# A change to a kernel

A Trainium2 kernel in Tile for eight cores. Each change is traced through the code before it is run; then its result is given, and at the end why.

## The inputs

From the reference program:

~~~python
kernel_name = 'mk_macaron_d1_jaxref_r8_ae141d'
_drawn_inputs = setup_float32
def setup_float32(seed: int=0):
    np.random.seed(seed)
    _w = jnp.asarray
    def _L0_attn_setup():
        import jax, jax.numpy as jnp
        import numpy as np
        B, T, D, H, R = (4, 512, 128, 16, 32)
        DH = D // H
        key = jax.random.key(0)
        ks = jax.random.split(key, 5)
        s = 0.02
        return {'x': jax.random.normal(ks[0], (B, T, D), dtype=jnp.float32), 'Wq': jax.random.normal(ks[1], (D, D), dtype=jnp.float32) * s, 'bq': jnp.zeros((D,), dtype=jnp.float32), 'Wd': jax.random.normal(ks[2], (D, R), dtype=jnp.float32) * s, 'bd': jnp.zeros((R,), dtype=jnp.float32), 'Wu': jax.random.normal(ks[3], (R, 2 * D), dtype=jnp.float32) * s, 'bu': jnp.zeros((2 * D,), dtype=jnp.float32), 'Wo': jax.random.normal(ks[4], (D, D), dtype=jnp.float32) * s, 'bo': jnp.zeros((D,), dtype=jnp.float32)}
    _L0_attn_in = _L0_attn_setup()
    def _L0_ffn_setup():
        import jax, jax.numpy as jnp
        import numpy as np
        D_MODEL = 128
        D_FF = 512
        NUM_EXPERTS = 8
        TOP_K = 2
        BATCH = 4
        SEQ = 256
        key = jax.random.key(0)
        ks = jax.random.split(key, 8)
        s = 0.02
        x = jax.random.normal(ks[0], (BATCH, SEQ, D_MODEL), dtype=jnp.float32)
        router_w = jax.random.normal(ks[1], (D_MODEL, NUM_EXPERTS), dtype=jnp.float32) * s
        router_b = jnp.zeros((NUM_EXPERTS,), dtype=jnp.float32)
        W1 = jax.random.normal(ks[2], (NUM_EXPERTS, D_MODEL, D_FF), dtype=jnp.float32) * s
        b1 = jnp.zeros((NUM_EXPERTS, D_FF), dtype=jnp.float32)
        W2 = jax.random.normal(ks[3], (NUM_EXPERTS, D_FF, D_MODEL), dtype=jnp.float32) * s
        b2 = jnp.zeros((NUM_EXPERTS, D_MODEL), dtype=jnp.float32)
        return {'x': x, 'router_w': router_w, 'router_b': router_b, 'W1': W1, 'b1': b1, 'W2': W2, 'b2': b2}
    _L0_ffn_in = _L0_ffn_setup()
    _d = {'L0_attn_x': _L0_attn_in['x'], 'L0_attn_Wq': _L0_attn_in['Wq'], 'L0_attn_bq': _L0_attn_in['bq'], 'L0_attn_Wd': _L0_attn_in['Wd'], 'L0_attn_bd': _L0_attn_in['bd'], 'L0_attn_Wu': _L0_attn_in['Wu'], 'L0_attn_bu': _L0_attn_in['bu'], 'L0_attn_Wo': _L0_attn_in['Wo'], 'L0_attn_bo': _L0_attn_in['bo'], 'L0_ffn_router_w': _L0_ffn_in['router_w'], 'L0_ffn_router_b': _L0_ffn_in['router_b'], 'L0_ffn_W1': _L0_ffn_in['W1'], 'L0_ffn_b1': _L0_ffn_in['b1'], 'L0_ffn_W2': _L0_ffn_in['W2'], 'L0_ffn_b2': _L0_ffn_in['b2']}
    _x0 = _d['L0_attn_x']
    _d['L0_attn_x'] = jax.random.normal(jax.random.fold_in(jax.random.key(0), 1), (16, 256, 128), dtype=_x0.dtype)
    del _x0
    return _d
def setup_float32(seed=0):
    import zlib
    import numpy as np
    out = dict(_drawn_inputs(seed))
    spreads = {'L0_attn_bq': (0.0, 2.0),
     'L0_attn_bd': (0.0, 0.8),
     'L0_attn_bu': (0.0, 0.314),
     'L0_attn_bo': (0.0, 0.1),
     'L0_ffn_router_b': (0.0, 0.1),
     'L0_ffn_b1': (0.0, 0.372),
     'L0_ffn_b2': (0.0, 0.1)}
    factors = {'L0_attn_Wq': 22.752, 'L0_attn_Wd': 8.0, 'L0_attn_Wu': 8.0}
    for name, (base, spread) in spreads.items():
        noise = np.random.default_rng([zlib.crc32(name.encode()), seed]).standard_normal(out[name].shape)
        drawn = base * np.exp(spread * noise) if base else spread * noise
        out[name] = jnp.asarray(drawn.astype(out[name].dtype))
    for name, factor in factors.items():
        out[name] = (out[name] * factor).astype(out[name].dtype)
    return out
def setup_inputs():
    return {k: jnp.asarray(v).astype(jnp.bfloat16) for k, v in setup_float32(0).items()}
~~~

## The kernel

This version passes the check below. Lines that stand in the diff are not repeated here, as marked.

~~~python
import ml_dtypes
import numpy as np
import concourse.tile as tile
from concourse import bass, mybir
from concourse.libnrt import (
    PhysicalAddress,
    get_dma_mask_from_physical,
    logical_to_physical_core_id,
)
N_CORES = 8
BF = mybir.dt.bfloat16
F32 = mybir.dt.float32
ACTF = mybir.ActivationFunctionType
ALU = mybir.AluOpType
AX = mybir.AxisListType
E = 8
D = 128
FF = 512
H = 16
# ... lines 20 to 28 stand in the diff
    fold[127, :] = -1.0
    fold[:, 127] = 0.0
    iota = np.tile(np.arange(8, dtype=np.float32), (128, 4))
    mask = np.kron(np.eye(16, dtype=np.float32), np.ones((8, 8), np.float32))
    bf = ml_dtypes.bfloat16
    return np.concatenate([ident, fold, iota], axis=1).astype(bf), mask.astype(bf)
def kernel(tc: tile.TileContext, ins: dict, outs: list) -> None:
    nc = tc.nc
    out = outs[0]
    x = ins["L0_attn_x"]
    W1, b1 = ins["L0_ffn_W1"], ins["L0_ffn_b1"]
    W2, b2 = ins["L0_ffn_W2"], ins["L0_ffn_b2"]
    pools = []
    def pool(name, bufs, **kw):
        p = tc.tile_pool(name=name, bufs=bufs, **kw)
# ... lines 44 to 52 stand in the diff
    warm = cst.tile([128, 512], BF, name="warm")
    nc.vector.memset(warm[:], 0.0)
    eps_ln = cst.tile([128, 1], F32, name="eps_ln")
# ... lines 56 to 61 stand in the diff
    xin = [cst.tile([128, TJ, D], BF, name=f"xin{b}") for b in range(NB)]
    ctab = cst.tile([128, 2 * 128 + 32], BF, name="ctab")
    maskt = cst.tile([128, 128], BF, name="maskt")
    w1raw = [cst.tile([128, 2, FF], BF, name=f"w1raw{i}") for i in range(4)]
    w1f = cst.tile([128, E, FF], BF, name="w1f")
    w2 = [cst.tile([128, 2, 4, D], BF, name=f"w2_{i}") for i in range(4)]
    rwr = cst.tile([128, E], BF, name="rwr")
    rwf = cst.tile([128, E], BF, name="rwf")
    b2s = cst.tile([E, D], BF, name="b2s")
    b2h = cst.tile([E, D], BF, name="b2h")
    wqr = cst.tile([128, D], BF, name="wqr")
    wqf = cst.tile([128, D], BF, name="wqf")
    wdr = cst.tile([128, R], BF, name="wdr")
    wdT = cst.tile([R + 1, 128], BF, name="wdT")
    wur = cst.tile([R + 1, 2 * D], BF, name="wur")
    wkv = cst.tile([128, 2, D], BF, name="wkv")
    wor = cst.tile([128, D], BF, name="wor")
    bob = cst.tile([128, D], BF, name="bob")
    c1, c2 = _consts()
    cd1 = nc.inline_tensor(c1, name="ctab_const")
    cd2 = nc.inline_tensor(c2, name="mask_const")
    def row(ap):
        return ap.rearrange("(o n) -> o n", o=1)
    def load_x(b):
        nc.sync.dma_start(out=xin[b][:], in_=x[b].rearrange("(p j) d -> p j d", j=TJ))
    def load_w1(i):
        nc.sync.dma_start(out=w1raw[i][:], in_=W1[2 * i : 2 * i + 2].rearrange("e k f -> k e f"))
    def load_w2(i):
        nc.sync.dma_start(
            out=w2[i][:], in_=W2[2 * i : 2 * i + 2].rearrange("e (p c) d -> p e c d", c=4)
        )
# ... lines 93 to 101 stand in the diff
    load_w1(2)
    load_w1(3)
    load_w2(2)
    load_w2(3)
    xh = {}
    for key in ("a0", "a1", "b0", "b1", "c0", "c1"):
        xh[key] = cst.tile([128, TJ, D], BF, name=f"xh_{key}")
        nc.gpsimd.memset(xh[key][:, :, 127:128], 1.0)
    vt = []
    for b in range(NB):
        vt.append(cst.tile([128, TJ, D + 1], BF, name=f"vt{b}"))
# ... lines 113 to 119 stand in the diff
    nc.gpsimd.dma_start(out=wur[0:R, :], in_=ins["L0_attn_Wu"][:])
    nc.gpsimd.dma_start(out=wur[R : R + 1, :], in_=row(ins["L0_attn_bu"][:]))
    nc.gpsimd.dma_start(out=wqr[:], in_=ins["L0_attn_Wq"][:])
    nc.gpsimd.dma_start(out=wqf[127:128, :], in_=row(ins["L0_attn_bq"][:]))
# ... lines 124 to 324 stand in the diff
                rank = arm.logical % N_CORES
                me = arm.pa.phys
                root = logical_to_physical_core_id(arm.logical - rank, arm.node_id_4, trn_type="TRN2")
                if rank != 0:
                    pa = PhysicalAddress.from_phys(root, node_id=arm.node_id_4)
                    cc.remote_dma(
                        every[:, rank, b, :],
                        ob[b][:].rearrange("p j d -> p (j d)"),
                        remote_sem=cc.sems[b],
                        pid=pa.pnc,
                        routing_id=pa.rid,
                        dma_engine_mask=get_dma_mask_from_physical(me, root),
                    )
                else:
                    if b == 0:
                        cc.wait_entry_barrier(synchronizes=[every[:]])
                    n = sum(
                        bin(
                            get_dma_mask_from_physical(
                                logical_to_physical_core_id(arm.logical + r, arm.node_id_4, trn_type="TRN2"), root
                            )
                        ).count("1")
                        for r in range(1, N_CORES)
                    )
                    cc.wait_inc(cc.sems[b], n, acquire=[every[:]])
            ov = out[:].rearrange("(r b) (p j) d -> b p r (j d)", b=NB, j=TJ)[b]
            nc.sync.dma_start(out=ov[:, 0:1, :], in_=ob[b][:].rearrange("p j d -> p (j d)").unsqueeze(1))
            nc.sync.dma_start(out=ov[:, 1:, :], in_=every[:, 1:, b, :])
    for p in reversed(pools):
        p.__exit__(None, None, None)
~~~

## The check

Each version is built for the chip and then run in the instruction-level simulator with its race detector on. The run must end, and the outputs must be finite and agree with the reference within bounds. A version can fail by a data race, a semaphore race, a deadlock, NaN or inf, wrong values, a read of memory that it has not written, or a refusal by the build. The simulator fills memory that was never written with NaN and refuses most reads of bytes that still belong to an earlier tile. Tile gives a tile its slot at its first write; tiles of one tag take their slots in the order in which the code first writes them, while other ready work may be reordered; a deadlock over slots is found when the kernel is built.

## Change 1, to the kernel above

~~~diff
--- before.py
+++ after.py
@@ -20,9 +20,77 @@
 NB = 2
 TJ = 2
 R = 32
-N_WARM = 9
+N_WARM = 8
 def input_shard_spec():
     return {"L0_attn_x": (("core_a", "core_b", "hbm"), None, None)}
+PE, ACT, DVE, POOL = "pe", "act", "dve", "pool"
+def _lat(a, b):
+    if a is None:
+        return 0
+    if a == b:
+        return 0 if a == PE else 127
+    return 195 if PE in (a, b) else 140
+class _Op:
+    __slots__ = ("opts", "fn", "deps", "prio", "take", "free", "end", "eng", "at")
+    def __init__(self, opts, fn, deps, prio, take, free, at):
+        self.opts, self.fn, self.deps, self.prio = opts, fn, deps, prio
+        self.take, self.free, self.at = take, free, at
+        self.end = self.eng = None
+class _Plan:
+    def __init__(self, slots):
+        self.ops = []
+        self.slots = {k: [0] * n for k, n in slots.items()}
+    def add(self, opts, fn, deps=(), prio=0, take=None, free=None, at=0):
+        if isinstance(opts, tuple):
+            opts = [opts]
+        op = _Op(opts, fn, [d for d in deps if d is not None], prio, take, free or [], at)
+        self.ops.append(op)
+        return op
+    def order(self):
+        left = list(self.ops)
+        t = dict.fromkeys((PE, ACT, DVE, POOL), 0)
+        pending = {}
+        for op in self.ops:
+            for k in op.free:
+                pending[k] = pending.get(k, 0) + 1
+        last = dict.fromkeys(pending, 0)
+        owner = {}
+        out = []
+        while left:
+            best = None
+            for op in left:
+                if any(d.end is None for d in op.deps):
+                    continue
+                lo = op.at
+                if op.take:
+                    free = self.slots[op.take[0]]
+                    if not free:
+                        continue
+                    lo = max(lo, min(free))
+                for eng, dur in op.opts:
+                    r = lo
+                    for d in op.deps:
+                        r = max(r, d.end + _lat(d.eng, eng))
+                    st = max(r, t[eng])
+                    key = (st + dur - min(o[1] for o in op.opts) + op.prio, op.prio)
+                    if best is None or key < best[0]:
+                        best = (key, op, eng, st, dur)
+            _, op, eng, st, dur = best
+            left.remove(op)
+            op.eng, op.end = eng, st + dur
+            t[eng] = op.end
+            if op.take:
+                f = self.slots[op.take[0]]
+                f.remove(min(f))
+                owner[op.take[1]] = op.take[0]
+            for k in op.free:
+                last[k] = max(last[k], op.end + 200)
+                pending[k] -= 1
+                if pending[k] == 0:
+                    self.slots[owner[k]].append(last[k])
+            out.append((st, len(out), op))
+        out.sort(key=lambda v: v[:2])
+        return [v[2] for v in out]
 def _consts():
     ident = np.eye(128, dtype=np.float32)
     fold = np.eye(128, dtype=np.float32)
@@ -44,9 +112,8 @@
         pools.append(p)
         return p.__enter__()
     cst = pool("cst", 1)
-    work = pool("work", 2)
-    hp = pool("hp", 4)
-    psh = pool("psh", 2, space=bass.MemoryType.PSUM)
+    hp = pool("hp", 32)
+    psh = pool("psh", 4, space=bass.MemoryType.PSUM)
     psy = pool("psy", 2, space=bass.MemoryType.PSUM)
     psm = pool("psm", 2, space=bass.MemoryType.PSUM)
     nc.scalar.preload_act_table_set("natural_log_exp_and_others")
@@ -56,6 +123,8 @@
     eps_z = cst.tile([128, 1], F32, name="eps_z")
     nc.vector.memset(eps_ln[:], 1e-5)
     nc.vector.memset(eps_z[:], 1e-6)
+    mhalf = cst.tile([128, 1], F32, name='mhalf')
+    nc.vector.memset(mhalf[:], -0.5)
     for _ in range(N_WARM):
         pw = psm.tile([128, 512], F32, name="ps_m")
         nc.tensor.matmul(pw[:], lhsT=warm[:, 0:128], rhs=warm[:], start=True, stop=True)
@@ -93,9 +162,10 @@
     load_x(0)
     nc.scalar.dma_start(out=ctab[:], in_=cd1[:])
     load_w1(0)
+    nc.scalar.dma_start(out=rwr[:], in_=ins["L0_ffn_router_w"][:])
+    nc.scalar.dma_start(out=rwf[127:128, :], in_=row(ins["L0_ffn_router_b"][:]))
     nc.scalar.dma_start(out=w1f[127:128, :, :].rearrange("o e f -> o (e f)"), in_=row(b1[:].rearrange("e f -> (e f)")))
     load_w2(0)
-    nc.scalar.dma_start(out=rwr[:], in_=ins["L0_ffn_router_w"][:])
     load_w1(1)
     load_x(1)
     load_w2(1)
@@ -113,7 +183,8 @@
         nc.gpsimd.memset(vt[b][:, :, 128:129], 1.0)
     nc.gpsimd.memset(wdT[R : R + 1, :], 0.0)
     nc.gpsimd.memset(wdT[R : R + 1, 127:128], 1.0)
-    nc.gpsimd.dma_start(out=rwf[127:128, :], in_=row(ins["L0_ffn_router_b"][:]))
+    every = cst.tile([128, N_CORES, NB, TJ * D], BF, name="every")
+    nc.gpsimd.memset(every[:], 0.0)
     nc.gpsimd.dma_start(out=b2s[:], in_=b2[:])
     nc.gpsimd.dma_start(out=wdr[:], in_=ins["L0_attn_Wd"][:])
     nc.gpsimd.dma_start(out=wdT[0:R, 127:128], in_=ins["L0_attn_bd"][:].rearrange("(n o) -> n o", o=1))
@@ -124,201 +195,368 @@
     nc.gpsimd.dma_start(out=maskt[:], in_=cd2[:])
     nc.gpsimd.dma_start(out=wor[:], in_=ins["L0_attn_Wo"][:])
     nc.gpsimd.dma_start(out=bob[:], in_=row(ins["L0_attn_bo"][:]).broadcast_to([128, D]))
-    every = cst.tile([128, N_CORES, NB, TJ * D], BF, name="every")
-    nc.gpsimd.memset(every[:], 0.0)
     ident = ctab[:, 0:128]
     fold = ctab[:, 128:256]
     iota = ctab[:, 256:288]
     mask = maskt[:]
-    def fold_w1(e):
-        ps = psm.tile([128, 512], F32, name="ps_m")
-        nc.tensor.matmul(ps[:], lhsT=fold, rhs=w1raw[e // 2][:, e % 2, :], start=True, stop=True)
-        if e % 2 == 0:
-            nc.scalar.copy(out=w1f[0:127, e, :], in_=ps[0:127, :])
+    plan = _Plan({"h": 4, "y": 2, "m": 2})
+    T = {}
+    def new(key, p, shape, dt, **kw):
+        T[key] = p.tile(shape, dt, name="_".join(str(k) for k in key), **kw)
+        return T[key]
+    def psmall(key, shape, dt):
+        T[key] = psm.tile(shape, dt, name="_".join(str(k) for k in key), tag="ps_m")
+        return T[key]
+    def copy(eng, out_, in_):
+        if eng == ACT:
+            nc.scalar.copy(out=out_, in_=in_)
         else:
-            nc.vector.tensor_copy(out=w1f[0:127, e, :], in_=ps[0:127, :])
-    def fold_router():
-        ps = psm.tile([128, E], F32, name="ps_rw", tag="ps_m")
-        nc.tensor.matmul(ps[:], lhsT=fold, rhs=rwr[:], start=True, stop=True)
-        nc.vector.tensor_copy(out=rwf[0:127, :], in_=ps[0:127, :])
-    def fold_attn1():
-        ps = psm.tile([128, 128], F32, name="ps_f1", tag="ps_m")
-        nc.tensor.matmul(ps[:], lhsT=fold, rhs=wqr[:], start=True, stop=True)
-        nc.scalar.copy(out=wqf[0:127, :], in_=ps[0:127, :])
-        ps = psm.tile([R, 128], F32, name="ps_f2", tag="ps_m")
-        nc.tensor.matmul(ps[:], lhsT=wdr[:], rhs=fold, start=True, stop=True)
-        nc.scalar.copy(out=wdT[0:R, 0:127], in_=ps[:, 0:127])
-    def fold_attn2():
-        ps = psm.tile([128, 256], F32, name="ps_f3", tag="ps_m")
-        nc.tensor.matmul(ps[:], lhsT=wdT[:], rhs=wur[:], start=True, stop=True)
-        nc.vector.tensor_copy(
-            out=wkv[:].rearrange("p t (h d) -> p t h d", h=H), in_=ps[:].rearrange("p (h t d) -> p t h d", h=H, t=2)
-        )
-    def layernorm(src, key):
-        st = work.tile([128, TJ, 6], F32, name="st")
-        mv = work.tile([128, TJ, 2], F32, name="mv")
+            nc.vector.tensor_copy(out=out_, in_=in_)
+    def mm(n):
+        return int(n * 0.5)
+    fold_ops = {}
+    def fold_w1(e, prio, at):
+        def f1(_):
+            ps = psmall(("fw", e), [128, 512], F32)
+            nc.tensor.matmul(ps[:], lhsT=fold, rhs=w1raw[e // 2][:, e % 2, :], start=True, stop=True)
+        m = plan.add((PE, mm(512)), f1, prio=prio, take=("m", ("fw", e)), at=at)
+        fold_ops[e] = plan.add(
+            [(ACT, 478), (DVE, 598)],
+            lambda eng: copy(eng, w1f[0:127, e, :], T["fw", e][0:127, :]),
+            [m], prio, free=[("fw", e)],
+        )
+    def small_fold(key, n, emit, evac, cost, prio, at, deps=()):
+        m = plan.add((PE, mm(n)), emit, deps, prio, take=("m", (key,)), at=at)
+        return plan.add([(ACT, cost), (DVE, cost + 20)], evac, [m], prio, free=[(key,)])
+    def fold_router(prio, at):
+        def f(_):
+            ps = psmall(("fr",), [128, E], F32)
+            nc.tensor.matmul(ps[:], lhsT=fold, rhs=rwr[:], start=True, stop=True)
+        return small_fold("fr", 128, f, lambda eng: copy(eng, rwf[0:127, :], T[("fr",)][0:127, :]), 100, prio, at)
+    def fold_attn(prio, at):
+        def f1(_):
+            ps = psmall(("fq",), [128, 128], F32)
+            nc.tensor.matmul(ps[:], lhsT=fold, rhs=wqr[:], start=True, stop=True)
+        def f2(_):
+            ps = psmall(("fd",), [R, 128], F32)
+            nc.tensor.matmul(ps[:], lhsT=wdr[:], rhs=fold, start=True, stop=True)
+        def f3(_):
+            ps = psmall(("fkv",), [128, 256], F32)
+            nc.tensor.matmul(ps[:], lhsT=wdT[:], rhs=wur[:], start=True, stop=True)
+        a = small_fold("fq", 128, f1, lambda eng: copy(eng, wqf[0:127, :], T[("fq",)][0:127, :]), 180, prio, at)
+        b = small_fold("fd", 128, f2, lambda eng: copy(eng, wdT[0:R, 0:127], T[("fd",)][:, 0:127]), 180, prio, at)
+        c = small_fold(
+            "fkv", 256, f3,
+            lambda eng: copy(
+                eng, wkv[:].rearrange("p t (h d) -> p t h d", h=H),
+                T[("fkv",)][:].rearrange("p (h t d) -> p t h d", h=H, t=2),
+            ), 300, prio, at, [b],
+        )
+        return [a, c]
+    def layernorm(u, src, sdeps, prio, at=0, first=False):
+        st = cst.tile([128, TJ, 6], F32, name=f"st{u}")
+        mv = cst.tile([128, TJ, 2], F32, name=f"mv{u}")
+        lnv = cst.tile([128, TJ, 1], F32, name=f"lnv{u}")
+        rstd = cst.tile([128, TJ, 1], F32, name=f"rstd{u}")
+        xT = cst.tile([128, TJ * 128], BF, name=f"xT{u}")
+        t = xh[u]
+        T["xT", u] = xT
+        ag = []
+        sts = [
+            plan.add((DVE, 202), lambda _, j=j: nc.vector.bn_stats(out=st[:, j, :], in_=src()[:, j, :]), [sdeps[j]], prio, at=at)
+            for j in range(TJ)
+        ]
         for j in range(TJ):
-            nc.vector.bn_stats(out=st[:, j, :], in_=src[:, j, :])
-            nc.vector.bn_aggr(out=mv[:, j, :], in_=st[:, j, :])
-        lnv = work.tile([128, TJ, 1], F32, name="lnv")
-        rstd = work.tile([128, TJ, 1], F32, name="rstd")
-        nc.scalar.activation(out=lnv[:], in_=mv[:, :, 1:2], func=ACTF.Ln, bias=eps_ln[:])
-        nc.scalar.activation(out=rstd[:], in_=lnv[:], func=ACTF.Exp, scale=-0.5)
-        t = xh[key]
-        ps = psm.tile([128, TJ * 128], BF, name="ps_t", tag="ps_m")
+            ag.append(
+                plan.add((DVE, 75), lambda _, j=j: nc.vector.bn_aggr(out=mv[:, j, :], in_=st[:, j, :]), [sts[j]], prio)
+            )
+        if first:
+            a = plan.add(
+                (ACT, 188),
+                lambda _: nc.scalar.activation(out=lnv[:], in_=mv[:, :, 1:2], func=ACTF.Ln, bias=eps_ln[:]), ag, prio,
+            )
+            a = plan.add(
+                (ACT, 95), lambda _: nc.scalar.activation(out=rstd[:], in_=lnv[:], func=ACTF.Exp, scale=-0.5), [a], prio
+            )
+        else:
+            a = plan.add(
+                (POOL, 130),
+                lambda _: nc.gpsimd.tensor_tensor(
+                    out=lnv[:], in0=mv[:, :, 1:2], in1=eps_ln[:].unsqueeze(1).broadcast_to([128, TJ, 1]), op=ALU.add
+                ), ag, prio,
+            )
+            a = plan.add(
+                (POOL, 130),
+                lambda _: nc.gpsimd.tensor_tensor(
+                    out=rstd[:], in0=lnv[:], in1=mhalf[:].unsqueeze(1).broadcast_to([128, TJ, 1]), op=ALU.pow
+                ), [a], prio,
+            )
+        tr = []
+        def trans(j):
+            if j == 0:
+                psmall(("pt", u), [128, TJ * 128], BF)
+            nc.tensor.transpose(T["pt", u][:, j * 128 : (j + 1) * 128], t[:, j, :], ident)
         for j in range(TJ):
-            eng = nc.vector if j == 0 else nc.gpsimd
-            eng.tensor_scalar(
-                out=t[:, j, 0:127], in0=src[:, j, 0:127], scalar1=mv[:, j, 0:1], scalar2=rstd[:, j, :],
-                op0=ALU.subtract, op1=ALU.mult,
-            )
-            nc.tensor.transpose(ps[:, j * 128 : (j + 1) * 128], t[:, j, :], ident)
-        xT = work.tile([128, TJ * 128], BF, name="xT", bufs=3)
-        nc.vector.tensor_copy(out=xT[:], in_=ps[:])
-        return xT
-    def route(src, xT):
-        ps = psm.tile([128, TJ, E], F32, name="ps_r", tag="ps_m")
+            ap = plan.add(
+                (DVE, 256),
+                lambda _, j=j: nc.vector.tensor_scalar(
+                    out=t[:, j, 0:127], in0=src()[:, j, 0:127], scalar1=mv[:, j, 0:1], scalar2=rstd[:, j, :],
+                    op0=ALU.subtract, op1=ALU.mult,
+                ), [a], prio,
+            )
+            tr.append(
+                plan.add((PE, mm(128)), lambda _, j=j: trans(j), [ap] + tr, prio, take=("m", ("pt", u)) if j == 0 else None)
+            )
+        return plan.add(
+            [(DVE, 198), (ACT, 264)], lambda eng: copy(eng, xT[:], T["pt", u][:]), tr, prio, free=[("pt", u)]
+        )
+    def route(u, src, x_op, extra, prio):
+        xT = T["xT", u]
+        def t_(n, shape, dt=F32):
+            return cst.tile(shape, dt, name=f"{n}{u}")
+        lg, mx = t_("lg", [128, TJ, E]), t_("mx", [128, TJ, 8])
+        ix = t_("ix", [128, TJ, 8], mybir.dt.uint32)
+        d, ex, den = t_("gd", [128, TJ, 1]), t_("gex", [128, TJ, 1]), t_("gden", [128, TJ, 1])
+        g, idf = t_("gg", [128, TJ, 2]), t_("idf", [128, TJ, 2])
+        oh, c = t_("oh", [128, TJ, 2, E]), t_("c", [128, TJ, E])
+        cb, cT = t_("cb", [128, TJ, E], BF), t_("cT", [E, TJ * 128], BF)
+        acc = t_("acc", [128, TJ, D])
+        T["c", u], T["acc", u] = c, acc
+        V = nc.vector
+        def logits(_):
+            ps = psmall(("pr", u), [128, TJ, E], F32)
+            for j in range(TJ):
+                nc.tensor.matmul(ps[:, j, :], lhsT=xT[:, j * 128 : (j + 1) * 128], rhs=rwf[:], start=True, stop=True)
+        o = plan.add((PE, 130), logits, [x_op, extra], prio, take=("m", ("pr", u)))
+        o = plan.add((DVE, 81), lambda _: V.tensor_copy(out=lg[:], in_=T["pr", u][:]), [o], prio, free=[("pr", u)])
+        mo = [plan.add((DVE, 77), lambda _, j=j: V.max(out=mx[:, j, :], in_=lg[:, j, :]), [o], prio) for j in range(TJ)]
+        od = plan.add(
+            (DVE, 71), lambda _: V.tensor_tensor(out=d[:], in0=mx[:, :, 1:2], in1=mx[:, :, 0:1], op=ALU.subtract), mo, prio
+        )
+        oe = plan.add((ACT, 95), lambda _: nc.scalar.activation(out=ex[:], in_=d[:], func=ACTF.Exp), [od], prio)
+        io = [
+            plan.add((DVE, 77), lambda _, j=j: V.max_index(out=ix[:, j, :], in_max=mx[:, j, :], in_values=lg[:, j, :]), [mo[j]], prio)
+            for j in range(TJ)
+        ]
+        o1 = plan.add((DVE, 71), lambda _: V.tensor_copy(out=idf[:], in_=ix[:, :, 0:2]), io, prio)
+        o1 = plan.add(
+            (DVE, 102),
+            lambda _: V.tensor_tensor(
+                out=oh[:], in0=iota.rearrange("p (j k e) -> p j k e", j=TJ, k=2),
+                in1=idf[:].unsqueeze(3).broadcast_to([128, TJ, 2, E]), op=ALU.is_equal,
+            ), [o1], prio,
+        )
+        o2 = plan.add(
+            (DVE, 70), lambda _: V.tensor_scalar(out=den[:], in0=ex[:], scalar1=1.0, scalar2=None, op0=ALU.add), [oe], prio
+        )
+        o2 = plan.add((DVE, 81), lambda _: V.reciprocal(out=g[:, :, 0:1], in_=den[:]), [o2], prio)
+        o2 = plan.add(
+            (DVE, 71), lambda _: V.tensor_tensor(out=g[:, :, 1:2], in0=g[:, :, 0:1], in1=ex[:], op=ALU.mult), [o2], prio
+        )
+        o2 = plan.add(
+            (DVE, 102),
+            lambda _: V.tensor_tensor(
+                out=oh[:], in0=oh[:], in1=g[:].unsqueeze(3).broadcast_to([128, TJ, 2, E]), op=ALU.mult
+            ), [o1, o2], prio,
+        )
+        oc = plan.add(
+            (DVE, 85), lambda _: V.tensor_tensor(out=c[:], in0=oh[:, :, 0, :], in1=oh[:, :, 1, :], op=ALU.add), [o2], prio
+        )
+        o = plan.add((POOL, 136), lambda _: nc.gpsimd.tensor_copy(out=cb[:], in_=c[:]), [oc], prio)
+        def tr(_):
+            ps = psmall(("pc", u), [E, TJ * 128], BF)
+            for j in range(TJ):
+                nc.tensor.transpose(ps[:, j * 128 : (j + 1) * 128], cb[:, j, :], ident)
+        def b2mm(_):
+            ps = psmall(("pb", u), [128, TJ, D], F32)
+            for j in range(TJ):
+                nc.tensor.matmul(ps[:, j, :], lhsT=cT[:, j * 128 : (j + 1) * 128], rhs=b2h[:], start=True, stop=True)
+        o = plan.add((PE, 200), tr, [o], prio, take=("m", ("pc", u)))
+        o = plan.add([(DVE, 198), (ACT, 264)], lambda eng: copy(eng, cT[:], T["pc", u][:]), [o], prio, free=[("pc", u)])
+        o = plan.add((PE, 300), b2mm, [o], prio, take=("m", ("pb", u)))
+        oa = plan.add(
+            (DVE, 335), lambda _: V.tensor_tensor(out=acc[:], in0=T["pb", u][:], in1=src()[:], op=ALU.add), [o], prio,
+            free=[("pb", u)],
+        )
+        return oc, oa
+    def ffn(u, x_op, route_ops, prio, folds=None, dst=None):
+        xT, c, acc = T["xT", u], T["c", u], T["acc", u]
+        prev = [route_ops[1]] * TJ
+        for e in range(E):
+            pr = prio + 12 * e
+            wv = w1f[:, e, :].rearrange("k (p c) -> k c p", c=4)
+            def up(s, e=e, wv=wv):
+                ph = T["ph", u, e, s] = psh.tile([128, 2, TJ * 128], F32, name="ph")
+                for f in range(2):
+                    nc.tensor.matmul(ph[:, f, :], lhsT=wv[:, 2 * s + f, :], rhs=xT[:], start=True, stop=True)
+            def relu(eng, s, e=e):
+                if s == 0 and ("h", u, e) not in T or ("h", u, e) not in T:
+                    T["h", u, e] = hp.tile([128, 4, TJ * 128], BF, name="h")
+                dst_ = T["h", u, e][:, 2 * s : 2 * s + 2, :]
+                src_ = T["ph", u, e, s][:]
+                if eng == ACT:
+                    nc.scalar.activation(out=dst_, in_=src_, func=ACTF.Relu, scale=0.5)
+                else:
+                    nc.vector.tensor_scalar(out=dst_, in0=src_, scalar1=0.0, scalar2=0.5, op0=ALU.max, op1=ALU.mult)
+            def down(j, e=e):
+                py = T["py", u, e, j] = psy.tile([128, D], F32, name="py")
+                h = T["h", u, e]
+                for f in range(4):
+                    nc.tensor.matmul(
+                        py[:], lhsT=h[:, f, j * 128 : (j + 1) * 128], rhs=w2[e // 2][:, e % 2, f, :],
+                        start=f == 0, stop=f == 3,
+                    )
+            def comb(j, e=e):
+                d_ = dst if (dst is not None and e == E - 1) else acc
+                nc.vector.scalar_tensor_tensor(
+                    out=d_[:, j, :], in0=T["py", u, e, j][:], scalar=c[:, j, e : e + 1],
+                    in1=acc[:, j, :], op0=ALU.mult, op1=ALU.add,
+                )
+            ev = []
+            for s in range(2):
+                o = plan.add(
+                    (PE, mm(512)), lambda _, s=s, up=up: up(s), [x_op, folds[e] if folds else None], pr,
+                    take=("h", ("ph", u, e, s)),
+                )
+                ev.append(
+                    plan.add(
+                        [(ACT, 478), (DVE, 598)], lambda eng, s=s, relu=relu: relu(eng, s), [o], pr,
+                        free=[("ph", u, e, s)],
+                    )
+                )
+            nxt = []
+            for j in range(TJ):
+                o = plan.add((PE, mm(512)), lambda _, j=j, down=down: down(j), ev, pr, take=("y", ("py", u, e, j)))
+                nxt.append(
+                    plan.add((DVE, 263), lambda _, j=j, comb=comb: comb(j), [o, prev[j], route_ops[0]], pr, free=[("py", u, e, j)])
+                )
+            prev = nxt
+        return prev
+    def attn(b, src, sdeps, folds, prio):
+        u = f"b{b}"
+        V = nc.vector
+        def t_(n, shape, dt=F32):
+            return cst.tile(shape, dt, name=f"{n}{u}")
+        x1b = t_("x1b", [128, TJ, D])
+        obo = plan.add(
+            (POOL, 623),
+            lambda _: nc.gpsimd.tensor_tensor(
+                out=x1b[:], in0=src()[:], in1=bob[:].unsqueeze(1).broadcast_to([128, TJ, D]), op=ALU.add
+            ), sdeps, prio + 500,
+        )
+        ox = layernorm(u, src, sdeps, prio)
+        xT = T["xT", u]
+        ek, k = t_("ek", [128, TJ, D], BF), t_("kk", [128, TJ, D], BF)
+        eq, q = t_("eq", [128, TJ * 128], BF), t_("qq", [128, TJ * 128], BF)
+        kd, ksum = t_("kd", [128, 2, D], BF), t_("ksum", [128, 1])
+        z, o_ = t_("z", [128, TJ * 128]), t_("o", [128, TJ * 128], BF)
+        x2 = t_("x2", [128, TJ, D])
+        def kv(_):
+            ps = psmall(("pkv", u), [128, TJ, 2, D], F32)
+            for j in range(TJ):
+                nc.tensor.matmul(ps[:, j, :, :], lhsT=xT[:, j * 128 : (j + 1) * 128], rhs=wkv[:], start=True, stop=True)
+        def qm(_):
+            ps = psmall(("pq", u), [128, TJ * 128], F32)
+            nc.tensor.matmul(ps[:], lhsT=wqf[:], rhs=xT[:], start=True, stop=True)
+        okv = plan.add((PE, mm(512)), kv, [ox, folds[1]], prio, take=("m", ("pkv", u)))
+        oq = plan.add((PE, mm(256)), qm, [ox, folds[0]], prio, take=("m", ("pq", u)))
+        oek = plan.add(
+            (ACT, 264), lambda _: nc.scalar.activation(out=ek[:], in_=T["pkv", u][:, :, 0, :], func=ACTF.Exp), [okv], prio
+        )
+        ov = plan.add(
+            [(ACT, 264), (DVE, 331)], lambda eng: copy(eng, vt[b][:, :, 0:128], T["pkv", u][:, :, 1, :]), [okv], prio,
+            free=[("pkv", u)],
+        )
+        o = plan.add(
+            (DVE, 135), lambda _: V.tensor_scalar(out=ek[:], in0=ek[:], scalar1=1.0, scalar2=None, op0=ALU.min), [oek], prio
+        )
+        ok = plan.add(
+            (DVE, 335),
+            lambda _: V.scalar_tensor_tensor(
+                out=k[:], in0=T["pkv", u][:, :, 0, :], scalar=0.0, in1=ek[:], op0=ALU.max, op1=ALU.add
+            ), [o], prio, free=[("pkv", u)],
+        )
+        oeq = plan.add((ACT, 264), lambda _: nc.scalar.activation(out=eq[:], in_=T["pq", u][:], func=ACTF.Exp), [oq], prio + 5)
+        o = plan.add(
+            (DVE, 135), lambda _: V.tensor_scalar(out=eq[:], in0=eq[:], scalar1=1.0, scalar2=None, op0=ALU.min), [oeq], prio + 5
+        )
+        oqq = plan.add(
+            (DVE, 335),
+            lambda _: V.scalar_tensor_tensor(out=q[:], in0=T["pq", u][:], scalar=0.0, in1=eq[:], op0=ALU.max, op1=ALU.add),
+            [o], prio + 5, free=[("pq", u)],
+        )
+        def ctx(_):
+            ps = psmall(("pctx", u), [128, D + 1], F32)
+            for j in range(TJ):
+                nc.tensor.matmul(ps[:], lhsT=k[:, j, :], rhs=vt[b][:, j, :], start=j == 0, stop=j == TJ - 1)
+        oc = plan.add((PE, mm(258)), ctx, [ok, ov], prio, take=("m", ("pctx", u)))
+        o1 = plan.add((DVE, 65), lambda _: V.tensor_copy(out=ksum[:], in_=T["pctx", u][:, 128:129]), [oc], prio, free=[("pctx", u)])
+        o2 = plan.add(
+            (DVE, 202), lambda _: V.tensor_tensor(out=kd[:, 0, :], in0=T["pctx", u][:, 0:128], in1=mask, op=ALU.mult),
+            [oc], prio, free=[("pctx", u)],
+        )
+        o1 = plan.add(
+            (DVE, 163), lambda _: V.tensor_scalar(out=kd[:, 1, :], in0=mask, scalar1=ksum[:], scalar2=None, op0=ALU.mult),
+            [o1], prio,
+        )
+        def den(_):
+            ps = psmall(("pd", u), [128, TJ * 128], F32)
+            nc.tensor.matmul(ps[:], lhsT=kd[:, 1, :], rhs=q[:], start=True, stop=True)
+        def num(_):
+            ps = psmall(("pn", u), [128, TJ * 128], F32)
+            nc.tensor.matmul(ps[:], lhsT=kd[:, 0, :], rhs=q[:], start=True, stop=True)
+        od = plan.add((PE, mm(256)), den, [o1, oqq], prio, take=("m", ("pd", u)))
+        on = plan.add((PE, mm(256)), num, [o2, oqq], prio, take=("m", ("pn", u)))
+        o = plan.add(
+            (ACT, 310), lambda _: nc.scalar.activation(out=z[:], in_=T["pd", u][:], func=ACTF.Ln, bias=eps_z[:]), [od], prio,
+            free=[("pd", u)],
+        )
+        o = plan.add((ACT, 264), lambda _: nc.scalar.activation(out=z[:], in_=z[:], func=ACTF.Exp, scale=-1.0), [o], prio)
+        o = plan.add(
+            (DVE, 335), lambda _: V.tensor_tensor(out=o_[:], in0=T["pn", u][:], in1=z[:], op=ALU.mult), [o, on], prio,
+            free=[("pn", u)],
+        )
+        res = []
+        def proj(j):
+            ps = psmall(("po", u, j), [128, D], F32)
+            nc.tensor.matmul(ps[:], lhsT=o_[:, j * 128 : (j + 1) * 128], rhs=wor[:], start=True, stop=True)
         for j in range(TJ):
-            nc.tensor.matmul(ps[:, j, :], lhsT=xT[:, j * 128 : (j + 1) * 128], rhs=rwf[:], start=True, stop=True)
-        lg = work.tile([128, TJ, E], F32, name="lg")
-        nc.vector.tensor_copy(out=lg[:], in_=ps[:])
-        mx = work.tile([128, TJ, 8], F32, name="mx")
-        ix = work.tile([128, TJ, 8], mybir.dt.uint32, name="ix")
-        for j in range(TJ):
-            nc.vector.max(out=mx[:, j, :], in_=lg[:, j, :])
-            nc.vector.max_index(out=ix[:, j, :], in_max=mx[:, j, :], in_values=lg[:, j, :])
-        d = work.tile([128, TJ, 1], F32, name="gd")
-        nc.vector.tensor_tensor(out=d[:], in0=mx[:, :, 1:2], in1=mx[:, :, 0:1], op=ALU.subtract)
-        g = work.tile([128, TJ, 2], F32, name="gg")
-        ex = work.tile([128, TJ, 1], F32, name="gex")
-        nc.scalar.activation(out=ex[:], in_=d[:], func=ACTF.Exp)
-        idf = work.tile([128, TJ, 2], F32, name="idf")
-        nc.vector.tensor_copy(out=idf[:], in_=ix[:, :, 0:2])
-        oh = work.tile([128, TJ, 2, E], F32, name="oh")
-        nc.vector.tensor_tensor(
-            out=oh[:], in0=iota.rearrange("p (j k e) -> p j k e", j=TJ, k=2),
-            in1=idf[:].unsqueeze(3).broadcast_to([128, TJ, 2, E]), op=ALU.is_equal,
-        )
-        den = work.tile([128, TJ, 1], F32, name="gden")
-        nc.vector.tensor_scalar(out=den[:], in0=ex[:], scalar1=1.0, scalar2=None, op0=ALU.add)
-        nc.vector.reciprocal(out=g[:, :, 0:1], in_=den[:])
-        nc.vector.tensor_tensor(out=g[:, :, 1:2], in0=g[:, :, 0:1], in1=ex[:], op=ALU.mult)
-        nc.gpsimd.tensor_tensor(
-            out=oh[:], in0=oh[:], in1=g[:].unsqueeze(3).broadcast_to([128, TJ, 2, E]), op=ALU.mult
-        )
-        c = work.tile([128, TJ, E], F32, name="c", bufs=3)
-        nc.gpsimd.tensor_tensor(out=c[:], in0=oh[:, :, 0, :], in1=oh[:, :, 1, :], op=ALU.add)
-        cb = work.tile([128, TJ, E], BF, name="cb")
-        nc.gpsimd.tensor_copy(out=cb[:], in_=c[:])
-        pc = psm.tile([E, TJ * 128], BF, name="pc", tag="ps_m")
-        for j in range(TJ):
-            nc.tensor.transpose(pc[:, j * 128 : (j + 1) * 128], cb[:, j, :], ident)
-        cT = work.tile([E, TJ * 128], BF, name="cT")
-        nc.vector.tensor_copy(out=cT[:], in_=pc[:])
-        pb = psm.tile([128, TJ, D], F32, name="pb", tag="ps_m")
-        for j in range(TJ):
-            nc.tensor.matmul(pb[:, j, :], lhsT=cT[:, j * 128 : (j + 1) * 128], rhs=b2h[:], start=True, stop=True)
-        acc = work.tile([128, TJ, D], F32, name="acc", bufs=3)
-        nc.vector.tensor_tensor(out=acc[:], in0=pb[:], in1=src[:], op=ALU.add)
-        return c, acc
-    def expert(e, xT, c, acc, dst):
-        ph = psh.tile([128, 4, TJ * 128], F32, name="ph")
-        wv = w1f[:, e, :].rearrange("k (p c) -> k c p", c=4)
-        for f in range(4):
-            nc.tensor.matmul(ph[:, f, :], lhsT=wv[:, f, :], rhs=xT[:], start=True, stop=True)
-        h = hp.tile([128, 4, TJ * 128], BF, name="h")
-        nc.scalar.activation(out=h[:], in_=ph[:], func=ACTF.Relu, scale=0.5)
-        py = psy.tile([128, TJ, D], F32, name="py")
-        for j in range(TJ):
-            for f in range(4):
-                nc.tensor.matmul(
-                    py[:, j, :], lhsT=h[:, f, j * 128 : (j + 1) * 128], rhs=w2[e // 2][:, e % 2, f, :],
-                    start=f == 0, stop=f == 3,
+            op = plan.add((PE, mm(128)), lambda _, j=j: proj(j), [o], prio, take=("m", ("po", u, j)))
+            res.append(
+                plan.add(
+                    (DVE, 198),
+                    lambda _, j=j: V.tensor_tensor(out=x2[:, j, :], in0=T["po", u, j][:], in1=x1b[:, j, :], op=ALU.add),
+                    [op, obo], prio, free=[("po", u, j)],
                 )
-        for j in range(TJ):
-            nc.vector.scalar_tensor_tensor(
-                out=dst[:, j, :], in0=py[:, j, :], scalar=c[:, j, e : e + 1],
-                in1=acc[:, j, :], op0=ALU.mult, op1=ALU.add,
-            )
-    def attn(b, x1, key):
-        xT = layernorm(x1, key)
-        x1b = work.tile([128, TJ, D], F32, name="x1b")
-        nc.gpsimd.tensor_tensor(
-            out=x1b[:], in0=x1[:], in1=bob[:].unsqueeze(1).broadcast_to([128, TJ, D]), op=ALU.add
-        )
-        pkv = psm.tile([128, TJ, 2, D], F32, name="pkv", tag="ps_m")
-        for j in range(TJ):
-            nc.tensor.matmul(
-                pkv[:, j, :, :], lhsT=xT[:, j * 128 : (j + 1) * 128], rhs=wkv[:], start=True, stop=True
-            )
-        pq = psm.tile([128, TJ * 128], F32, name="pq", tag="ps_m")
-        nc.tensor.matmul(pq[:], lhsT=wqf[:], rhs=xT[:], start=True, stop=True)
-        ek = work.tile([128, TJ, D], BF, name="ek")
-        nc.scalar.activation(out=ek[:], in_=pkv[:, :, 0, :], func=ACTF.Exp)
-        nc.scalar.copy(out=vt[b][:, :, 0:128], in_=pkv[:, :, 1, :])
-        nc.vector.tensor_scalar(out=ek[:], in0=ek[:], scalar1=1.0, scalar2=None, op0=ALU.min)
-        k = work.tile([128, TJ, D], BF, name="kk")
-        nc.vector.scalar_tensor_tensor(
-            out=k[:], in0=pkv[:, :, 0, :], scalar=0.0, in1=ek[:], op0=ALU.max, op1=ALU.add
-        )
-        pc = psm.tile([128, D + 1], F32, name="pctx", tag="ps_m")
-        for j in range(TJ):
-            nc.tensor.matmul(pc[:], lhsT=k[:, j, :], rhs=vt[b][:, j, :], start=j == 0, stop=j == TJ - 1)
-        eq = work.tile([128, TJ * 128], BF, name="eq")
-        nc.scalar.activation(out=eq[:], in_=pq[:], func=ACTF.Exp)
-        nc.vector.tensor_scalar(out=eq[:], in0=eq[:], scalar1=1.0, scalar2=None, op0=ALU.min)
-        q = work.tile([128, TJ * 128], BF, name="qq")
-        nc.vector.scalar_tensor_tensor(out=q[:], in0=pq[:], scalar=0.0, in1=eq[:], op0=ALU.max, op1=ALU.add)
-        kd = work.tile([128, 2, D], BF, name="kd")
-        ksum = work.tile([128, 1], F32, name="ksum")
-        nc.vector.tensor_copy(out=ksum[:], in_=pc[:, 128:129])
-        nc.vector.tensor_scalar(out=kd[:, 1, :], in0=mask, scalar1=ksum[:], scalar2=None, op0=ALU.mult)
-        nc.vector.tensor_tensor(out=kd[:, 0, :], in0=pc[:, 0:128], in1=mask, op=ALU.mult)
-        pn = psm.tile([128, 2, TJ * 128], F32, name="pn", tag="ps_m")
-        nc.tensor.matmul(pn[:, 1, :], lhsT=kd[:, 1, :], rhs=q[:], start=True, stop=True)
-        nc.tensor.matmul(pn[:, 0, :], lhsT=kd[:, 0, :], rhs=q[:], start=True, stop=True)
-        z = work.tile([128, TJ * 128], F32, name="z")
-        nc.scalar.activation(out=z[:], in_=pn[:, 1, :], func=ACTF.Ln, bias=eps_z[:])
-        nc.scalar.activation(out=z[:], in_=z[:], func=ACTF.Exp, scale=-1.0)
-        o = work.tile([128, TJ * 128], BF, name="o")
-        nc.vector.tensor_tensor(out=o[:], in0=pn[:, 0, :], in1=z[:], op=ALU.mult)
-        po = psm.tile([128, TJ, D], F32, name="po", tag="ps_m")
-        for j in range(TJ):
-            nc.tensor.matmul(po[:, j, :], lhsT=o[:, j * 128 : (j + 1) * 128], rhs=wor[:], start=True, stop=True)
-        x2 = work.tile([128, TJ, D], F32, name="x2")
-        nc.vector.tensor_tensor(out=x2[:], in0=po[:], in1=x1b[:], op=ALU.add)
-        return x2
+            )
+        T["x2", b] = x2
+        return res
     ob = [cst.tile([128, TJ, D], BF, name=f"ob{b}") for b in range(NB)]
-    nc.vector.tensor_scalar(out=b2h[:], in0=b2s[:], scalar1=0.5, scalar2=None, op0=ALU.mult)
-    xTa = layernorm(xin[0], "a0")
-    fold_router()
-    fold_w1(0)
-    fold_w1(1)
-    ca, acca = route(xin[0], xTa)
+    W1_AT = [3500, 5200, 7000, 7800]
+    CH = -250
+    xa = layernorm("a0", lambda: xin[0], [None, None], CH, at=2300, first=True)
+    fr = fold_router(CH, 3000)
     for e in range(E):
-        if e + 2 < E:
-            fold_w1(e + 2)
-        if e == 3:
-            xTb = layernorm(xin[1], "a1")
-        if e == 4:
-            fold_attn1()
-        if e == 5:
-            cb_, accb = route(xin[1], xTb)
-        if e == 6:
-            fold_attn2()
-        expert(e, xTa, ca, acca, acca)
-    x2a = attn(0, acca, "b0")
-    xTa2 = layernorm(x2a, "c0")
-    ca2, acca2 = route(x2a, xTa2)
-    for e in range(E):
-        expert(e, xTb, cb_, accb, accb)
-    x2b = attn(1, accb, "b1")
-    xTb2 = layernorm(x2b, "c1")
-    cb2, accb2 = route(x2b, xTb2)
-    for e in range(E):
-        expert(e, xTa2, ca2, acca2, ob[0] if e == E - 1 else acca2)
-    for e in range(E):
-        expert(e, xTb2, cb2, accb2, ob[1] if e == E - 1 else accb2)
+        fold_w1(e, CH + 40 * e, W1_AT[e // 2])
+    ra = route("a0", lambda: xin[0], xa, fr, CH)
+    h2 = plan.add((DVE, 102), lambda _: nc.vector.tensor_scalar(out=b2h[:], in0=b2s[:], scalar1=0.5, scalar2=None, op0=ALU.mult), at=4500)
+    pa = ffn("a0", xa, ra, 0, folds=fold_ops)
+    xb = layernorm("a1", lambda: xin[1], [None, None], 300, at=6500, first=True)
+    rb = route("a1", lambda: xin[1], xb, fr, 300)
+    fa = fold_attn(400, 9000)
+    pb = ffn("a1", xb, rb, 150, folds=fold_ops)
+    s2 = attn(0, lambda: T["acc", "a0"], pa, fa, CH)
+    xa2 = layernorm("c0", lambda: T["x2", 0], s2, CH)
+    ra2 = route("c0", lambda: T["x2", 0], xa2, fr, CH)
+    pa2 = ffn("c0", xa2, ra2, 300, dst=ob[0])
+    t2 = attn(1, lambda: T["acc", "a1"], pb, fa, CH)
+    xb2 = layernorm("c1", lambda: T["x2", 1], t2, CH)
+    rb2 = route("c1", lambda: T["x2", 1], xb2, fr, CH)
+    ffn("c1", xb2, rb2, 450, dst=ob[1])
+    E_ = mybir.EngineType
+    with tc.manual_schedule(engines={E_.PE, E_.Activation, E_.DVE, E_.Pool}):
+        for op in plan.order():
+            op.fn(op.eng)
     with tc.collective(replica_groups=[list(range(N_CORES))], shared_outs=[every[:]], sems=NB) as cc:
         for b in range(NB):
             for arm in tc.SwitchCoreId([mybir.EngineType.Pool], n=256):
~~~

### Trace

1. Hunks in diff order.
   - `N_WARM` goes from 9 to 8. New classes `_Op` and `_Plan` hold operations and order them by a modelled start time.
   - Pools: `work` goes, `hp` has 32 buffers, `psh` has 4, and `psy` and `psm` stay at 2.
   - `mhalf` is new. `rwr` and the `rwf` bias row move to the scalar queue. `every` and its memset move earlier.
   - The bodies become planned operations with `cst` tiles per unit: `ph` is two tiles per expert, `py` and `po` one per `j`, and `pd` and `pn` split. Later `rstd` uses Pool `ALU.pow`.
   - Emission runs inside `tc.manual_schedule` for four engines. The collective tail is unchanged.

2. PSUM space. `ph` is `[128, 2, 256]` F32, which is 2048 bytes, one bank; four make four banks. `py` at 512 bytes pads to a bank, two of them. `ps_m` tiles reach at most 2048 bytes (`fw`, `pkv`), two of them. The total is 4+2+2 = 8 banks, exactly what exists.

3. SBUF space. `h` is 2048 bytes times 32 = 64 KiB. `w1raw`, `w1f`, `w2` and `every` are 8 KiB each, 32 KiB in all. The per-unit tiles are 1 KiB or less each, a few tens of KiB together. The sum is far below the roughly 208 KiB usable.

4. Do two `cst` tiles share a tag? In `attn`, `u` is `b0`, and `t_("o", [128, TJ * 128], BF)` is named `ob0`. The output `ob[0]` is also named `f"ob{b}"` = `ob0`, in a one-buffer pool. So the two share one slot of 512 bytes. `ob[0]` is requested first, but the slot is given at the first write. `o_` is written by the `pn` times `z` multiply and last read by `proj(1)`. `ob[0]` is first written by `comb` at `e == E - 1` of unit `c0`, whose input is `x2`, made from both `proj` results. So `o_` is finished before `ob[0]` needs the slot, and `o_` is never read again. The same holds for `ob1` and `c1`. The collision costs nothing.

5. Other names: `ca0`, `cba0`, `cTa0`, `cc0`, `zb0`, `x2b0`, `x1bb0`, `stb0` are all distinct from each other and from the fixed tiles. The 32 `h` tiles (4 units × 8 experts) each have a slot.

6. Can the emission put a reader before its writer? A planned dependent starts no earlier than `d.end + _lat(...)`, every duration is positive, and the final sort is by start. Any listed dependency is therefore emitted first, and the question is which ones are not listed.

7. `b2mm` reads `b2h`, yet its list is only `[o]`; the writer `h2` is an independent DVE operation with `at=4500`. Does `h2` come first? Running the planner by hand: `bn_stats` 2300–2704 and the second `bn_aggr` ends at 2906. Ln runs 3046–3234 and Exp 3361–3456. The two applies run 3596–4108. `fr` takes one m slot, `fw0` the other; `fw1`, with key 3546, takes the slot of `fr` before the transpose. The `fw1` evacuation on DVE runs 4207–4805.

8. Continuing: `fw0`'s slot is free at 4629, the transposes run 4629–4757, and the `xT` copy is on DVE 4952–5150. Its key 4702 beats `h2`'s 4805. Then `fw2` has key 5030 and wins; the logits need a slot at 5350 and PE at 5456, key 5206. `h2` has key 5150 and is taken, at 5150–5252. The logits, max, gate, one-hot, `cb`, transpose and `cT` all stand between that and `b2mm`. So `h2` is emitted well before the first read of `b2h`.

9. Other unlisted edges. Units `c0` and `c1` pass no `folds`, but `pa` and `pb` already depend on every fold. `rwf` row 127, `w1f` row 127, `wdT`, `vt` column 128 and `xh` column 127 are written above the plan, so Tile orders the reads after them. `okv` names `folds[1]`, `oq` names `folds[0]`. The `fkv` matmul lists `[b]`, the `wdT` evacuation.

10. Late binding. Lambdas in loops carry `j=j`, `s=s`, `up=up`, `relu=relu`, `down=down`, `comb=comb`; `relu`, `down`, `comb` carry `e=e`. Reassigned names such as `o`, `o1`, `a` are operation handles and are never read in a lambda. `T["h", u, e]` is made by whichever half evacuates first.

11. Slots. All takes are on PE, whose planned time is monotone, and a take starts no earlier than the last freeing end plus 200. In the sorted emission the evacuations thus precede the next take, so live tiles never exceed 2, 4 and 2. The `free` lists cover the last readers: `pkv` has `ov` and `ok`, `pctx` has `o1` and `o2`, `pq` has `oqq` after `oeq`, and `pt` has its copy.

12. Could the planner itself run out of choices? `py` would jam if both slots held expert e+1 while e still needed one. `up`, evacuation and `down` of e carry a priority 12 lower and are ready sooner, so e goes first on the first, middle and last trips. `pn` may hold a slot while `pd` needs one; the other slot's holder does not wait for `pn`. A jam looks unlikely, though the full plan was not run by hand.

13. Accumulation. `py` sums four matmuls alone in its bank; `pctx` sums two alone. In `ph`, `pkv`, `pr` and `pb` each matmul has start and stop, so the second start clearing the bank's bits harms no sum. The Trainium skill states that only bits, not data, are cleared.

14. Operands. The Pool operations added (`add`, `pow`, the `cb` copy, `x1b`) read SBUF only; the skill forbids PSUM to that engine and none is used. The `pow` base is variance plus 1e-5, positive, with exponent -0.5, the same value as exp(-0.5 ln). The skill does not say whether `pow` is offered there. DVE relu is max then times 0.5, equal to the ACT form. Each DVE operation has at most one PSUM tensor input.

15. Two engines on one bank: ACT reads `pkv` for the Exp and DVE reads it for `k`. These are accesses to one Tile tensor, whose same-bank accesses Tile serialises. The halves of `ph` are separate tiles.

16. Collective. `every` is still zeroed before the collective, with its barrier and waits unchanged; `ob` is fully written by the two last `comb` operations of each unit.

17. Weighing: no step ends in a fault. The riskiest new access is the `b2h` read without a planned edge, closed by `h2` landing at 5150, ahead of `b2mm`. Next is the shared `ob0` slot, closed by the `x2` dependency. The remaining doubt is `pow` on Pool and the planner's full run. The forecast is that the version passes.

Verdict before the run: it passes the check (chance of passing: 83 in 100).

### Result

The version passed the check.

## Why change 1 passed

A near version deadlocked:

~~~text
concourse.bass_interp.DeadlockException: Deadlock detected!
Tile h_746 (needed by I-747, InstActivation from kernel.py::398) is waiting for a slot of tag 'h' (without tag= or offset=, a tile's tag is its name) of pool 'hp' (bufs=8); all of that tag's slots are held by h_584, h_602, h_638, h_651, h_675, h_687, h_698, h_735.
Tile ph_769 (needed by I-770, InstMatmult from kernel.py::391) is waiting for a slot of tag 'ph' (without tag= or offset=, a tile's tag is its name) of pool 'psh' (bufs=4); all of that tag's slots are held by ph_724, ph_730, ph_742, ph_758.
If the tiles on a line above must be live at the same time, raise bufs= for their tag or give some of them another tag.
[cut]
~~~

From that version to this one:

~~~diff
--- before.py
+++ after.py
@@ -113,5 +113,5 @@
         return p.__enter__()
     cst = pool("cst", 1)
-    hp = pool("hp", 8)
+    hp = pool("hp", 32)
     psh = pool("psh", 4, space=bass.MemoryType.PSUM)
     psy = pool("psy", 2, space=bass.MemoryType.PSUM)
~~~

The easiest place to break was the `h` pool under the planned order. The planner is told of only three slot kinds, `_Plan({"h": 4, "y": 2, "m": 2})`: `ph`, `py` and the `ps_m` tiles. The SBUF tile `h`, made inside `relu` by `hp.tile([128, 4, TJ * 128], BF, name="h")`, has no `take` and no `free`. So `plan.order()` may emit a ninth `relu` tile before the `down` operations that release an earlier one, and the emitted order is held by `tc.manual_schedule`.

The line that keeps this right is `hp = pool("hp", 32)`: four `ffn` calls times `E` = 8 experts give 32 `h` tiles, one slot each, so none ever waits for a release.

With `pool("hp", 8)` the message shows `h_746`, needed by an activation, waiting while eight `h` tiles hold every slot. `ph_769` then waits because four `ph` tiles are held; likely some of them await the blocked evacuations. The releasing `down` matmuls likely stand behind the `ph_769` matmul on PE; the printed part of the message does not name them. The rule comes from the message: tiles live together need as many slots. The build finds this cycle, so nothing reaches a chip.

The trace in hindsight. Step 5 decided it: "The 32 `h` tiles (4 units × 8 experts) each have a slot", recounted as 4 × 8 = 32. It did not add that `h` is absent from the planner's slots, which is why 8 slots could deadlock and why one slot per tile is safe. Step 11 covers only `ph`, `ps_m` and `py`, and its 4, 2 and 2 agree with `_Plan`.

Step 4 holds: `[128, TJ * 128]` in BF is 256 × 2 = 512 bytes per partition, and both names are `ob0`, so the two tiles share one slot.

Step 1 is false in saying that `rwr` moves to the scalar queue: its load was on `nc.scalar` before and only comes earlier there. The `rwf` bias row alone changes queue, from `nc.gpsimd` to `nc.scalar`. Step 14 is false in listing the `cb` copy and `x1b` among the Pool operations added: both were `nc.gpsimd` operations before; only the `add` and the `pow` are new there. Neither slip touches the verdict.

Step 12 rested on a guess about the planner's full run; the build and run settle it, with `pow` on Pool, for the checker.

To carry over. When a kernel's instructions are reordered by its own planner under a manual schedule, list every rotating tag the planner does not model and check that its `bufs` covers all tiles that can be live in the emitted order, at the safest one slot per tile.
